# A change to a kernel

A Trainium2 kernel in raw Bass. Each change is traced through the code before it is run; then its result is given, and at the end why.

## The inputs

From the reference program:

~~~python
kernel_name = 'mk_gps_d1_gnn_r8_794c06'
~~~

The reference program's inputs, by name, type and shape:

~~~text
x: float32 [6250, 256]
src: int32 [100000]
dst: int32 [100000]
edge_attr_16: float32 [100000, 16]
edge_attr_4: float32 [100000, 4]
L0_gnn_W_n: float32 [256, 256]
L0_gnn_attn_l: float32 [8, 32, 4]
L0_gnn_attn_r: float32 [8, 32, 4]
L0_gnn_attn_m: float32 [8, 16, 4]
L0_mix_w_qkv: float32 [1536, 256]
L0_mix_w_out: float32 [256, 512]
L0_mix_b_out: float32 [256]
L0_ffn_router_w: float32 [8, 256]
L0_ffn_w1: float32 [8, 682, 256]
L0_ffn_w2: float32 [8, 256, 682]
L0_ffn_w3: float32 [8, 682, 256]
~~~

## The kernel

This version passes the check below. Parts that the changes do not touch are left out, as marked.

~~~python
from contextlib import ExitStack
import numpy as np
import concourse.bass as bass
from concourse import mybir
P = 128
F32 = mybir.dt.float32
I32 = mybir.dt.int32
ALU = mybir.AluOpType
ACT = mybir.ActivationFunctionType
AX = mybir.AxisListType
ds = bass.ds
NODES, DIM = 6250, 256
EDGES, EPRO, TYPES = 100000, 16, 4
GHEADS, GDIM = 8, 32
MHEADS, MDIM = 8, 64
INNER = MHEADS * MDIM
EXPERTS, HID = 8, 682
# ... lines 18 to 20 left out
NT = 2 * -(-NODES // (2 * P))
NP = NT * P
KC = DIM // P
ET = 7
GROUP = ET * P
NG = 4 * -(-EDGES // (4 * GROUP))
# ... lines 27 to 30 left out
HT = GHEADS * TYPES
ROW = DIM + HT
AGG = DIM + GHEADS
HC = 6
HW = -(-HID // HC)
HP = HC * HW
SENT = DIM + 2
BLK = 2 * P
CAP = NP + BLK
NBLK = 2 * -(-((2 * NODES + EXPERTS * (BLK - 1)) // BLK) // 2)
TRASH = float(1 << 20)
def build(nc, x, src, dst, dst_first, dst_last, dst_head, dst_tail, dst_before, dst_after, dst_cols, mask, epro,
# ... lines 43 to 48 left out
    with ExitStack() as ctx:
        ident = ctx.enter_context(nc.sbuf_tensor("ident", [P, P], F32))
        iota_row = ctx.enter_context(nc.sbuf_tensor("iota_row", [P, P], F32))
        iota_col = ctx.enter_context(nc.sbuf_tensor("iota_col", [P, 1], F32))
        zeros = ctx.enter_context(nc.sbuf_tensor("zeros", [P, 512], F32))
# ... lines 54 to 60 left out
def turns(eng, count, last=False):
    def run(body):
        body(0)
        with eng.Fori(1, count - last) as i:
            body(i)
        if last:
            body(count - 1)
    return run
def is_first(i):
    return isinstance(i, int) and i == 0
def tools(nc, ctx, tag):
    def sb(name, shape, dt=F32):
        return ctx.enter_context(nc.sbuf_tensor(f"{tag}_{name}", shape, dt))
    def ps(name):
        return ctx.enter_context(nc.psum_tensor(f"{tag}_{name}", [P, 512], F32))
    taken = []
    ctx.callback(lambda: (nc.clear_and_free_semaphores(taken), nc.all_engine_barrier()))
    def sem(name):
        taken.append(nc.alloc_semaphore(f"{tag}_{name}"))
        return taken[-1]
    passed = sem("passed")
    def hold(eng):
        eng.sem_inc(passed, 1)
    def sems(name, n=2):
        return [sem(f"{name}{j}") for j in range(n)]
    return sb, ps, sem, sems, hold
def constants(nc, ident, iota_row, iota_col, zeros, eps_col):
    with ExitStack() as ctx:
        sb, ps, sem, sems, hold = tools(nc, ctx, "const")
# ... lines 90 to 107 left out
def project_and_mix(nc, x, w_n, w_nT, attn_lr, w_kvT, w_q, w_oT, ident, eps_col, zeros, xnT_d, table, er_table, agg_d, mix):
    WID = DIM + 2 * HT
# ... lines 110 to 112 left out
    TURNS = NT // 2
    with ExitStack() as ctx:
        sb, ps, sem, sems, hold = tools(nc, ctx, "proj")
# ... lines 116 to 122 left out
        xT, proj = sb("xT", [P, 2, KC, P]), sb("proj", [P, 2, WID])
# ... lines 124 to 127 left out
        pT, pP, pdots = ps("T"), [ps("P0"), ps("P1")], ps("dots")
# ... lines 129 to 131 left out
        x_in, stats_ok, mv_ok, sd_ok, rs_ok, xn_ok, turned, xT_ok, projected, proj_ok, stored = (
            sems(n) for n in ("x_in", "stats", "mv", "sd", "rs", "xn", "turned", "xT", "projected", "proj_ok", "stored"))
# ... lines 134 to 139 left out
        def exists(i, b, d):
            return not isinstance(i, int) or 0 <= 2 * i + b + d < NT
# ... lines 142 to 177 left out
        def _(dve):
# ... lines 179 to 219 left out
            w3 = wkv[:, :, :].rearrange("p k (g d) -> p (k g) d", d=MDIM)
# ... lines 221 to 295 left out
        def _(pe):
            def turn_nodes(i, b):
                pe.wait_ge(xn_ok[b], i + 1)
                pe.wait_ge(xT_ok[1 - b], i + b)
                for k in range(KC):
                    last = pe.transpose(pT[:, (b * KC + k) * P:(b * KC + k + 1) * P], xn[:, b, k * P:(k + 1) * P], ident[:, :])
                last.then_inc(turned[b], 1)
            def project(i, b):
                pe.wait_ge(xT_ok[b], i + 1)
                pe.wait_ge(proj_ok[b], i)
                for k in range(KC):
                    last = pe.matmul(pP[b][:, 0:WID], xT[:, b, k, :], wcat[:, k, :], start=(k == 0), stop=(k == KC - 1))
                last.then_inc(projected[b], 1)
            def keys_and_values(i, b):
                pe.wait_ge(kn_ok[b], i)
                pe.wait_ge(vc_ok[b], i)
                for h in range(2):
                    for k in range(KC):
                        last = pe.matmul(pkv[b][h][:, :], xT[:, b, k, :], wkv[:, k, h * INNER:(h + 1) * INNER],
                                         start=(k == 0), stop=(k == KC - 1))
                last.then_inc(kv_ok[b], 1)
            def dots(i, b):
                pe.wait_ge(kn_ok[b], i + 1)
                pe.wait_ge(vc_ok[b], i + 1)
                for q in range(PAIRS):
                    last = pe.matmul(pdots[:, q * P:(q + 1) * P], vc[:, b, q * P:(q + 1) * P],
# ... lines 322 to 324 left out
            for m in range(KC):
                for k in range(KC):
                    last = pe.matmul(pP[0][:, m * 2 * HT:(m + 1) * 2 * HT], wn_T[:, k, m * P:(m + 1) * P],
# ... lines 328 to 353 left out
            for c in range(KC):
                for q in range(PAIRS):
                    last = pe.matmul(pP[c][:, 0:DIM], wq[:, q, c * P:(c + 1) * P], t1[:, q, :],
                                     start=(q == 0), stop=(q == PAIRS - 1))
                last.then_inc(m_done, 1)
def edges(nc, src, dst, dst_first, dst_last, dst_head, dst_tail, dst_before, dst_after, dst_cols, mask, epro, attn_m,
# ... lines 360 to 362 left out
    with ExitStack() as ctx:
        sb, ps, sem, sems, hold = tools(nc, ctx, "edge")
# ... lines 365 to 396 left out
        penx_ok, osum_ok, stored, carry_up = (sems(n) for n in ("penx", "osum", "stored", "carry_up"))
# ... lines 398 to 402 left out
        def after(i, b):
# ... lines 404 to 409 left out
        def _(sp):
# ... lines 411 to 436 left out
            def store(g, c, u):
# ... lines 438 to 440 left out
                sp.wait_ge(stored[1 - c], 16 * (u + c))
                hold(sp)
                sp.dma_start(agg_d[ds(w, P), :], osum[:, c, :]).then_inc(stored[c], 16)
# ... lines 444 to 454 left out
            for c in range(2):
                sp.wait_ge(stored[c], 16 * (NG // 2))
# ... lines 457 to 474 left out
        def _(dve):
# ... lines 476 to 516 left out
            def step(i, b, front, back):
# ... lines 518 to 533 left out
                if front:
                    mk = mask_all[:, ds(g, 1), :, :].rearrange("p o t (h y) -> p (o t) h y", h=1).to_broadcast([P, ET, H, TT])
                    dve.wait_ge(z_ok[c], u + 1)
                    dve.tensor_tensor(z4, z4, mk, ALU.mult).then_inc(zm_ok[c], 1)
# ... lines 538 to 548 left out
                if front:
                    dve.wait_ge(s_ok[c], u + 1)
                    dve.scalar_tensor_tensor(e[:, c, :], e[:, c, :], SLOPE, e[:, c, :], ALU.mult, ALU.max).then_inc(e_ok[c], 1)
                if back:
                    dve.wait_ge(m3_ok[cp], up + 1)
                    dve.tensor_tensor(q[:, cp, :], e[:, cp, :], m3[:, cp, :], ALU.subtract).then_inc(q_ok[cp], 1)
                    dve.tensor_tensor(fd[:, cp, :], pB[0:1, cp * 2 * H:cp * 2 * H + H], m_ht[4][0:1, :, 0], ALU.subtract).then_inc(fd_ok[cp], 1)
# ... lines 556 to 562 left out
                if back:
                    g4 = G[:, bp, :, 0:DIM].rearrange("p t (h d) -> p t h d", h=H)
                    dve.wait_ge(p_ok[bp], ip + 1)
                    dve.tensor_tensor(g4, g4, G[:, bp, :, DIM:AGG].rearrange("p t (h o) -> p t h o", o=1)
                                      .to_broadcast([P, ET, H, GDIM]), ALU.mult).then_inc(msg_ok[bp], 1)
# ... lines 568 to 589 left out
                if back:
# ... lines 591 to 594 left out
                    dve.tensor_tensor(cs[:, cp, 0:DIM].rearrange("p (h d) -> p h d", h=H), pC[0:1, 0:DIM].rearrange("p (h d) -> p h d", h=H),
                                      fac[:, cp, :].rearrange("p (h o) -> p h o", o=1).to_broadcast([1, H, GDIM]), ALU.mult).then_inc(cs_ok[cp], 1)
                    dve.tensor_tensor(cs[:, cp, DIM:AGG], pC[0:1, DIM:AGG], fac[:, cp, :], ALU.mult).then_inc(cs_ok[cp], 1)
# ... lines 598 to 603 left out
        def _(act):
# ... lines 605 to 612 left out
            def spread_penalties(i, b):
                g, c, u = place(i, b)
                act.wait_ge(b_ok[c], u)
                for k, a in enumerate((pen_prev, pen_next)):
                    act.activation(penx[:, c, k, :].rearrange("p (h t) -> p h t", h=H), a[:, ds(g, 1), :].to_broadcast([P, H, ET]),
                                   ACT.Copy).then_inc(penx_ok[c], 1)
            def keep_sums(i, b):
# ... lines 620 to 624 left out
                if not (is_first(i) and b < 2):
                    act.wait_ge(stored[c], 16 * u)
                act.activation(osum[:, c, :], pO[c][:, 0:AGG], ACT.Copy).then_inc(osum_ok[c], 1)
# ... lines 628 to 652 left out
        def _(pe):
            pe.wait_ge(ready, 1)
            pe.wait_ge(small_in, 48)
            def scores(i, b):
# ... lines 657 to 660 left out
                for t in range(ET):
                    last = pe.matmul(pR[c][:, t * HT:(t + 1) * HT], oht[:, c, t * P:(t + 1) * P], erw[:, c, :], start=True, stop=True)
                last.then_inc(r_done[c], 1)
# ... lines 664 to 719 left out
def edges_of_wide_groups(nc, widest, src_all, dst_i, dst_first, rel, span, mask_all, edge_pens, e0, features, erw, pens,
# ... lines 721 to 723 left out
    with ExitStack() as ctx:
        sb, ps, sem, sems, hold = tools(nc, ctx, "wide")
# ... lines 726 to 733 left out
        cleared, loaded, gathered, indexed, edge_scores, spread = (
            sem(n) for n in ("cleared", "loaded", "gathered", "indexed", "edge_scores", "spread"))
        scored, scanned, tails_up, chain_scanned, turned, turned_back, shifted, scaled, weighted, fac_ok, fd_ok = (
            sem(n) for n in ("scored", "scanned", "tails_up", "chain_scanned", "turned", "turned_back", "shifted", "scaled",
                             "weighted", "fac", "fd"))
        messages, carried_ok, oh_ok, moved, summed, kept_ok, last_up, stored, osum_ok = (
            sem(n) for n in ("messages", "carried", "oh", "moved", "summed", "kept", "last_up", "stored", "osum"))
# ... lines 741 to 746 left out
        def _(sp):
            def group(g):
# ... lines 749 to 755 left out
                def window(v, j):
                    sp.wait_ge(osum_ok, v + 1)
                    hold(sp)
                    sp.dma_start(agg_d[ds(w + j * P, P), :], osum[:, 0, :]).then_inc(stored, 16)
                    sp.wait_ge(stored, v * 16 + 16)
# ... lines 761 to 782 left out
        def _(dve):
            def group(g):
# ... lines 785 to 794 left out
                dve.tensor_tensor(z4, z4, mk, ALU.mult).then_inc(scored, 1)
# ... lines 796 to 798 left out
                dve.scalar_tensor_tensor(e[:, :], e[:, :], SLOPE, e[:, :], ALU.mult, ALU.max).then_inc(scored, 1)
# ... lines 800 to 815 left out
                dve.tensor_tensor(turn[:, 0, :], rb[:, 0, 0:P], pens[:, 0, 0, :], ALU.add).then_inc(turned, 1)
                dve.tensor_tensor(turn[:, 1, :], lb[:, 0, 1:P + 1], pens[:, 0, 1, :], ALU.add).then_inc(turned, 1)
# ... lines 818 to 828 left out
                dve.tensor_tensor(e[:, :], e[:, :], m[:, :], ALU.subtract).then_inc(shifted, 1)
                dve.tensor_tensor(fd[:, :], pB[0:1, 0:H], m[0:1, :].rearrange("p (h t) -> p h t", h=H)[:, :, 0],
                                  ALU.subtract).then_inc(fd_ok, 1)
                g4 = G[:, 0, :, 0:DIM].rearrange("p t (h d) -> p t h d", h=H)
                dve.wait_ge(weighted, g + 1)
                dve.tensor_tensor(g4, g4, G[:, 0, :, DIM:AGG].rearrange("p t (h o) -> p t h o", o=1)
                                  .to_broadcast([P, ET, H, GDIM]), ALU.mult).then_inc(messages, 1)
                dve.wait_ge(fac_ok, g + 1)
                dve.wait_ge(kept_ok, g * NWIN)
                dve.tensor_tensor(carried[:, 0:DIM].rearrange("p (h d) -> p h d", h=H), kept[:, 0:DIM].rearrange("p (h d) -> p h d", h=H),
                                  fac[:, :].rearrange("p (h o) -> p h o", o=1).to_broadcast([1, H, GDIM]), ALU.mult).then_inc(carried_ok, 1)
                dve.tensor_tensor(carried[:, DIM:AGG], kept[:, DIM:AGG], fac[:, :], ALU.mult).then_inc(carried_ok, 1)
                dve.wait_ge(carried_ok, 2 * g + 2)
                def window(v, j):
                    dve.wait_ge(oh_ok, 2 * v)
                    if isinstance(j, int):
                        dve.tensor_copy(distance[:, :], rel[:, ds(g, 1), :].rearrange("p o t -> p (o t)")).then_inc(moved, 1)
                        dve.tensor_tensor(to_last[:, :], span[:, ds(g, 1)], iota_col[:, :], ALU.subtract).then_inc(moved, 1)
# ... lines 847 to 872 left out
        def _(act):
            def group(g):
                for k, a in enumerate((pen_prev, pen_next)):
                    act.wait_ge(kept_ok, g * NWIN)
                    act.activation(penx[:, k, :].rearrange("p (h t) -> p h t", h=H), a[:, ds(g, 1), :].to_broadcast([P, H, ET]),
                                   ACT.Copy).then_inc(spread, 1)
# ... lines 879 to 883 left out
                def window(v, j):
                    act.wait_ge(summed, v + 1)
                    act.wait_ge(stored, v * 16)
                    act.activation(osum[:, 0, :], pO[:, 0:AGG], ACT.Copy).then_inc(osum_ok, 1)
# ... lines 888 to 892 left out
        def _(pe):
            def group(g):
# ... lines 895 to 902 left out
                pe.wait_ge(turned, 2 * g + 2)
# ... lines 904 to 924 left out
def feed_forward(nc, x, xnT_d, agg_d, mix, b_out, router, w1T, w3T, w2T, ident, eps_col, zeros, out):
    E = EXPERTS
    sent_d = nc.dram_tensor("rows_by_expert", [E * CAP + BLK, SENT], F32).ap()
    y_d = nc.dram_tensor("expert_outputs", [2 * NP, DIM], F32).ap()
    with ExitStack() as outer:
        counts = outer.enter_context(nc.sbuf_tensor("counts", [P, E], F32))
        x2 = outer.enter_context(nc.sbuf_tensor("x_after_mixing", [P, NT, DIM], F32))
        with ExitStack() as inner:
            xn = inner.enter_context(nc.sbuf_tensor("x_normalised", [P, NT, DIM], F32))
# ... lines 934 to 938 left out
def combine(nc, x, xnT_d, agg_d, mix, b_out, router, ident, eps_col, x2, xn_kept, logits):
    E, TURNS = EXPERTS, NT // 2
    with ExitStack() as ctx:
        sb, ps, sem, sems, hold = tools(nc, ctx, "comb")
        xt, ag, xT = sb("x", [P, 2, DIM]), sb("agg", [P, 2, AGG]), sb("xT", [P, 2, KC * P])
# ... lines 944 to 947 left out
        pm, pT, pl = [ps("m0"), ps("m1")], [ps("T0"), ps("T1")], [ps("l0"), ps("l1")]
        const_in, ones_ok = sem("const_in"), sem("ones")
        tile_in, mixed, turned, xT2_ok, routed, lg_ok, kept = (
            sems(n) for n in ("tile_in", "mixed", "turned", "xT2", "routed", "lg", "kept"))
        den_ok, rden_ok, gr_ok, xa_ok, x2_ok, stats_ok, mv_ok, sd_ok, rs_ok, xn_ok = (
            sems(n) for n in ("den", "rden", "gr", "xa", "x2", "stats", "mv", "sd", "rs", "xn"))
        def other(i, b, d):
            return i + (b + d) // 2, (b + d) % 2
        def exists(i, b, d):
            return not isinstance(i, int) or 0 <= 2 * i + b + d < NT
        block = ctx.enter_context(nc.Block())
        @block.sync
        def _(sp):
            def load(i, b):
# ... lines 962 to 967 left out
                sp.dma_start(xT[:, b, :], xnT_d[ds(t, 1), :, :].rearrange("o p n -> (o p) n")).then_inc(tile_in[b], 16)
# ... lines 969 to 976 left out
        def _(dve):
# ... lines 978 to 983 left out
            def graph_part(i, b):
                dve.wait_ge(rden_ok[b], i + 1)
                dve.tensor_tensor(gr[:, b, :].rearrange("p (h d) -> p h d", h=GHEADS), ag[:, b, 0:DIM].rearrange("p (h d) -> p h d", h=GHEADS),
                                  rden[:, b, :].rearrange("p (h o) -> p h o", o=1).to_broadcast([P, GHEADS, GDIM]), ALU.mult).then_inc(gr_ok[b], 1)
# ... lines 988 to 996 left out
            def _(i):
                for b in range(2):
                    following, more = other(i, b, 1), exists(i, b, 1)
# ... lines 1000 to 1013 left out
                    if more:
                        graph_part(*following)
                    dve.wait_ge(sd_ok[b], i + 1)
                    dve.reciprocal(rs[:, b:b + 1], sd[:, b:b + 1]).then_inc(rs_ok[b], 1)
                    if more:
                        add_graph_part(*following)
                    dve.wait_ge(rs_ok[b], i + 1)
                    dve.wait_ge(turned[b], i)
                    dve.wait_ge(kept[b], i)
                    dve.tensor_scalar(xn[:, b, :], x2_t, mv[:, b, 0:1], rs[:, b:b + 1], ALU.subtract, ALU.mult).then_inc(xn_ok[b], 1)
        @block.scalar
        def _(act):
            def keep_logits(i, b):
                act.wait_ge(routed[b], i + 1)
                act.activation(logits[:, ds(2 * i + b, 1), :].rearrange("p o e -> p (o e)"), pl[b][:, 0:E], ACT.Copy).then_inc(lg_ok[b], 1)
            @turns(act, TURNS)
            def _(i):
                for b in range(2):
                    act.wait_ge(mv_ok[b], i + 1)
                    act.activation(sd[:, b:b + 1], mv[:, b, 1:2], ACT.Sqrt, bias=eps_col[:, 0:1]).then_inc(sd_ok[b], 1)
                    if not (is_first(i) and b == 0):
                        keep_logits(*other(i, b, -1))
                    act.wait_ge(turned[b], i + 1)
                    act.wait_ge(routed[b], i)
                    act.activation(xT2[:, b, :], pT[b][:, 0:KC * P], ACT.Copy).then_inc(xT2_ok[b], 1)
                    act.activation(xn_kept[:, ds(2 * i + b, 1), :].rearrange("p o n -> p (o n)"), xn[:, b, :], ACT.Copy).then_inc(kept[b], 1)
            keep_logits(TURNS - 1, 1)
        @block.tensor
        def _(pe):
            def attention_part(i, b):
                pe.wait_ge(tile_in[b], 48 * i + 48)
                pe.wait_ge(x2_ok[b], i)
                for k in range(KC):
                    pe.matmul(pm[b][:, 0:DIM], xT[:, b, k * P:(k + 1) * P], mix[:, k, :], start=(k == 0), stop=False)
                pe.matmul(pm[b][:, 0:DIM], one_row[:, :], bias[:, :], start=False, stop=True).then_inc(mixed[b], 1)
            def turn_nodes(i, b):
                pe.wait_ge(xn_ok[b], i + 1)
                pe.wait_ge(xT2_ok[b], i)
                for k in range(KC):
                    last = pe.transpose(pT[b][:, k * P:(k + 1) * P], xn[:, b, k * P:(k + 1) * P], ident[:, :])
                last.then_inc(turned[b], 1)
            def expert_logits(i, b):
                pe.wait_ge(xT2_ok[b], i + 1)
                pe.wait_ge(lg_ok[b], i)
                for k in range(KC):
                    last = pe.matmul(pl[b][:, 0:E], xT2[:, b, k * P:(k + 1) * P], rw[:, k, :], start=(k == 0), stop=(k == KC - 1))
                last.then_inc(routed[b], 1)
# ... lines 1061 to 1063 left out
            @turns(pe, TURNS, last=True)
            def _(i):
                for b in range(2):
                    if exists(i, b, 1):
                        attention_part(*other(i, b, 1))
                    if exists(i, b, -1):
                        expert_logits(*other(i, b, -1))
                    turn_nodes(i, b)
            expert_logits(TURNS - 1, 1)
def route(nc, xn, logits, sent_d, counts):
    E, RB = EXPERTS, 5
    with ExitStack() as ctx:
        sb, ps, sem, sems, hold = tools(nc, ctx, "route")
        iota_i, node_i, code = sb("iota_i", [P, E], I32), sb("node_i", [P, NT], I32), sb("code", [P, NT, 2], I32)
# ... lines 1078 to 1084 left out
        top, gates, slot, slot_i = sb("top", [P, 2, NT]), sb("gates", [P, NT, 2]), sb("slot", [P, NT, 2]), sb("slot_i", [P, NT, 2], I32)
        before = [sb("before0", wide), sb("before1", wide)]
        rows, slot_now = sb("rows", [P, RB, 2, SENT]), sb("slot_now", [P, RB, 2], I32)
        p_rank, p_total = ps("rank"), ps("total")
        counted, tri, own, exponents_in, exponents, chosen_ok, ranked, slots_ok, counts_ok = (
            sem(n) for n in ("counted", "tri", "own", "exponents_in", "exponents", "chosen", "ranked", "slots_ok", "counts_ok"))
        rows_ok, sent = sems("rows", RB), sems("sent", RB)
# ... lines 1092 to 1097 left out
        def _(pool):
# ... lines 1099 to 1106 left out
            @turns(pool, NT // RB)
            def _(i):
                for b in range(RB):
                    pool.wait_ge(rows_ok[b], 4 * i + 4)
                    hold(pool)
                    for k in range(2):
                        pool.indirect_dma_start(sent_d, bass.IndirectOffsetOnAxis(slot_now[:, b, k:k + 1], 0), rows[:, b, k, :], None,
                                                bounds_check=E * CAP - 1, oob_is_err=False).then_inc(sent[b], 16)
# ... lines 1115 to 1117 left out
        def _(dve):
# ... lines 1119 to 1125 left out
            dve.tensor_tensor(work[:, :, :], logits[:, :, :], over_experts(tile_max[:, :]), ALU.subtract).then_inc(exponents_in, 1)
# ... lines 1127 to 1129 left out
            then(dve.tensor_scalar(region[:, :], iota_e[:, :], float(CAP), None, ALU.mult))
            then(dve.tensor_scalar(valid[:, :], node_f[:, :], float(NODES), None, ALU.is_lt))
            then(dve.tensor_scalar(past_all[:, :], valid[:, :], -TRASH, TRASH, ALU.mult, ALU.add))
# ... lines 1133 to 1135 left out
            then(dve.tensor_tensor(prob[:, :, :], equal[:, :, :], over_experts(first[:, :]), ALU.mult))
            for k in range(2):
                left = (prob, work)[k]
                then(dve.tensor_reduce(top[:, k, :], left[:, :, :], AX.X, ALU.max))
                then(dve.tensor_tensor(equal[:, :, :], left[:, :, :], over_experts(top[:, k, :]), ALU.is_equal))
                then(dve.scalar_tensor_tensor(index[:, :, :], equal[:, :, :], -float(E), over_nodes(iota_e[:, :]), ALU.mult, ALU.add))
                then(dve.tensor_reduce(first[:, :], index[:, :, :], AX.X, ALU.min))
                then(dve.tensor_tensor(chosen[:, k, :, :], index[:, :, :], over_experts(first[:, :]), ALU.is_equal))
                if k == 0:
                    then(dve.scalar_tensor_tensor(work[:, :, :], chosen[:, 0, :, :], -2.0, prob[:, :, :], ALU.mult, ALU.add))
            then(dve.tensor_tensor(equal[:, :, :], chosen[:, 0, :, :], chosen[:, 1, :, :], ALU.add))
            dve.tensor_tensor(chosen_of[:, :, :], equal[:, :, :], over_experts(valid[:, :]), ALU.mult).then_inc(chosen_ok, 1)
# ... lines 1148 to 1150 left out
            for k in range(2):
                then(dve.tensor_tensor(gates[:, :, k], top[:, k, :], first[:, :], ALU.mult))
# ... lines 1153 to 1162 left out
            for k in range(2):
                then(dve.tensor_tensor(equal[:, :, :], chosen[:, k, :, :], index[:, :, :], ALU.mult))
# ... lines 1165 to 1167 left out
            @turns(dve, NT // RB)
            def _(i):
                for b in range(RB):
                    t = ds(RB * i + b, 1)
                    dve.wait_ge(sent[b], 32 * i)
                    dve.tensor_copy(rows[:, b, :, DIM:DIM + 1].bitcast(I32), code[:, t, :].rearrange("p o (k n) -> p (o k) n", n=1)).then_inc(rows_ok[b], 1)
                    dve.tensor_copy(rows[:, b, :, DIM + 1:SENT], gates[:, t, :].rearrange("p o (k n) -> p (o k) n", n=1)).then_inc(rows_ok[b], 1)
                    dve.tensor_copy(slot_now[:, b, :], slot_i[:, t, :].rearrange("p o k -> p (o k)")).then_inc(rows_ok[b], 1)
        @block.scalar
        def _(act):
            act.wait_ge(exponents_in, 1)
            act.activation(equal[:, :, :], work[:, :, :], ACT.Exp).then_inc(exponents, 1)
            @turns(act, NT // RB)
            def _(i):
                for b in range(RB):
                    act.wait_ge(sent[b], 32 * i)
                    act.activation(rows[:, b, :, 0:DIM], xn[:, ds(RB * i + b, 1), :].to_broadcast([P, 2, DIM]), ACT.Copy).then_inc(rows_ok[b], 1)
        @block.tensor
        def _(pe):
            pe.wait_ge(counted, 5)
            pe.wait_ge(chosen_ok, 1)
            every = chosen_of[:, :, :].rearrange("p t e -> p (t e)")
            pe.matmul(p_total[:, 0:NT * E], ones[:, :], every, start=True, stop=True)
            pe.matmul(p_rank[:, 0:NT * E], upper[:, :], every, start=True, stop=True).then_inc(ranked, 1)
def experts(nc, sent_d, counts, w1T, w3T, w2T, ident, zeros, y_d):
# ... lines 1193 to 1201 stand in the diff
        more, nblk, ends = sb("more", [1, E, J]), sb("nblk", [1, E]), sb("ends", [1, E])
        blk_i, blk_f = sb("blk_i", [1, NBLK], I32), sb("blk_f", [1, NBLK])
        past, which, took, start = sb("past", [1, NBLK, E]), sb("which", [1, NBLK]), sb("took", [1, NBLK, E]), sb("start", [1, NBLK])
        row_f, row0, ex_f = sb("row_f", [1, NBLK]), sb("row0", [1, NBLK]), sb("ex_f", [1, NBLK])
# ... lines 1206 to 1215 stand in the diff
            pool.iota(cap_i[:, :], [[CAP, E]], base=0, channel_multiplier=0).then_inc(counted, 1)
            pool.iota(step_i[:, :], [[BLK, J]], base=0, channel_multiplier=0).then_inc(counted, 1)
            pool.iota(blk_i[:, :], [[1, NBLK]], base=0, channel_multiplier=0).then_inc(counted, 1)
            pool.iota(filler[:, :, DIM:DIM + 1].bitcast(I32), [[0, TB], [0, 1]], base=2 * NP, channel_multiplier=0).then_inc(counted, 1)
            @turns(pool, NBLK // 2)
            def _(i):
                for b in range(2):
# ... lines 1223 to 1229 stand in the diff
        @block.vector
        def _(dve):
            n = 0
            def then(ins, sem=own):
                nonlocal n
                n += 1
                ins.then_inc(own, 1)
                dve.wait_ge(own, n)
            dve.wait_ge(counted, 4)
            then(dve.memset(filler[:, :, 0:DIM], 0.0))
            then(dve.memset(filler[:, :, DIM + 1:SENT], 0.0))
            then(dve.tensor_copy(cap_f[:, :], cap_i[:, :]))
            then(dve.tensor_copy(step_f[:, :], step_i[:, :]))
            then(dve.tensor_copy(blk_f[:, :], blk_i[:, :]))
            then(dve.tensor_copy(fill_i[:, :], counts[0:1, :]))
            then(dve.tensor_tensor(cnt[:, :], counts[0:1, :], cap_f[:, :], ALU.subtract))
            then(dve.tensor_tensor(more[:, :, :], cnt[:, :].rearrange("p (e o) -> p e o", o=1).to_broadcast([1, E, J]),
                                   step_f[:, :].rearrange("p (o j) -> p o j", o=1).to_broadcast([1, E, J]), ALU.is_gt))
            then(dve.tensor_reduce(nblk[:, :], more[:, :, :], AX.X, ALU.add))
            then(dve.tensor_copy(ends[:, :], nblk[:, :]))
            for e in range(1, E):
                then(dve.tensor_tensor(ends[:, e:e + 1], ends[:, e:e + 1], ends[:, e - 1:e], ALU.add))
            then(dve.tensor_tensor(past[:, :, :], blk_f[:, :].rearrange("p (s o) -> p s o", o=1).to_broadcast([1, NBLK, E]),
                                   ends[:, :].rearrange("p (o e) -> p o e", o=1).to_broadcast([1, NBLK, E]), ALU.is_ge))
            then(dve.tensor_reduce(which[:, :], past[:, :, :], AX.X, ALU.add))
            then(dve.tensor_tensor(took[:, :, :], past[:, :, :], nblk[:, :].rearrange("p (o e) -> p o e", o=1).to_broadcast([1, NBLK, E]), ALU.mult))
            then(dve.tensor_reduce(start[:, :], took[:, :, :], AX.X, ALU.add))
            then(dve.tensor_tensor(row0[:, :], blk_f[:, :], start[:, :], ALU.subtract))
            then(dve.tensor_scalar(row0[:, :], row0[:, :], float(BLK), None, ALU.mult))
            then(dve.scalar_tensor_tensor(row_f[:, :], which[:, :], float(CAP), row0[:, :], ALU.mult, ALU.add))
# ... lines 1260 to 1280 stand in the diff
            for e in range(E):
                r0 = sp.value_load(fill_i[0:1, e:e + 1], min_val=0, max_val=E * CAP - BLK)
# ... lines 1283 to 1364 stand in the diff
    steps = [(W * j, W, P) for j in range(whole)]
    steps += [(r // P, 1, min(P, NODES - r)) for r in range(whole * W * P, NODES, P)]
    with ExitStack() as ctx:
        sb, ps, sem, sems, hold = tools(nc, ctx, "fin")
        B = 3
        yt, ys = sb("y", [P, B, W, 2, DIM]), sb("ys", [P, B, W, DIM])
        y_in, sum_ok, done, stored = (sems(n, B) for n in ("y_in", "sum", "done", "stored"))
        block = ctx.enter_context(nc.Block())
        @block.sync
        def _(sp):
            for j, (t, w, n) in enumerate(steps):
                b, u = j % B, j // B
                sp.wait_ge(sum_ok[b], u)
                sp.dma_start(yt[0:n, b, 0:w, :, :], y_d[2 * t * P:2 * (t * P + (w - 1) * P + n), :]
                             .rearrange("(w p k) d -> p w k d", w=w, k=2)).then_inc(y_in[b], 16)
        @block.vector
        def _(dve):
            for j, (t, w, n) in enumerate(steps):
                b, u = j % B, j // B
                dve.wait_ge(y_in[b], 16 * u + 16)
                dve.wait_ge(stored[b], 16 * u)
# ... lines 1386 to 1389 left out
        def _(act):
            for j, (t, w, n) in enumerate(steps):
                b, u = j % B, j // B
                act.wait_ge(done[b], u + 1)
                act.dma_start(out[t * P:t * P + (w - 1) * P + n, :].rearrange("(w p) d -> p w d", w=w), ys[0:n, b, 0:w, :]).then_inc(stored[b], 16)
            for b in range(B):
                act.wait_ge(stored[b], 16 * ((len(steps) + B - 1 - b) // B))
def kernel(**inputs):
# ... lines 1398 to 1406 left out
    before = np.concatenate([np.full(1, -1, dst.dtype), tail[:-1]])
    after = np.concatenate([head[1:], np.full(1, -1, dst.dtype)])
    chain = [rows(v.reshape(NG, P), NG + 2) for v in (head, tail, before, after)]
    first, last = rows(grouped[:, 0, 0], NG + 2)[None], rows(grouped[:, -1, -1], NG + 2)[None]
# ... lines 1411 to 1420 left out
    def hidden_columns(w):
        out = np.zeros((EXPERTS, DIM, HP), w.dtype)
        out[:, :, :HID] = w.transpose(0, 2, 1)
        return out
    w2T = np.zeros((EXPERTS, HP, DIM), np.float32)
    w2T[:, :HID] = a["L0_ffn_w2"].transpose(0, 2, 1)
    arrays = dict(
        x=rows(a["x"], NP), src=src.reshape(NG, P, ET).transpose(1, 0, 2), dst=grouped.transpose(1, 0, 2),
        dst_first=first, dst_last=last, dst_head=chain[0], dst_tail=chain[1], dst_before=chain[2], dst_after=chain[3],
# ... lines 1430 to 1432 left out
        w1T=hidden_columns(a["L0_ffn_w1"]), w3T=hidden_columns(a["L0_ffn_w3"]), w2T=w2T)
# ... lines 1434 to 1440 left out
~~~

## The check

Each version is built for the chip and then run in the instruction-level simulator with its race detector on. The run must end, and the outputs must be finite and agree with the reference within bounds. A version can fail by a data race, a semaphore race, a deadlock, NaN or inf, wrong values, a read of memory that it has not written, or a refusal by the build. The simulator fills memory that was never written with NaN and refuses most reads of bytes that still belong to an earlier tile.

## Change 1, to the kernel above

~~~diff
--- before.py
+++ after.py
@@ -1193,9 +1193,15 @@
     E, TB = EXPERTS, BLK // P
     with ExitStack() as ctx:
         sb, ps, sem, sems, hold = tools(nc, ctx, "ffn")
-        w1, w3, w2 = sb("w1", [P, 2, KC, HP]), sb("w3", [P, 2, KC, HP]), sb("w2", [HW, 2, HC, DIM])
-        xr, xT, y = sb("xr", [P, 2, TB, SENT]), sb("xT", [P, 2, KC, BLK]), sb("y", [P, 2, TB, DIM])
-        s1, h = sb("s1", [HW, 2, 2, BLK]), sb("h", [HW, 3, 2, BLK])
+        F32R = mybir.dt.float32r
+        shapes = ([P, KC, HP], [P, KC, HP], [HW, HC, DIM])
+        w_whole = [sb(f"w_whole{j}", [p, n, m]) for j, (p, n, m) in enumerate(shapes)]
+        w_high = [sb(f"w_high{j}", [p, 2, n, m], F32R) for j, (p, n, m) in enumerate(shapes)]
+        w_low = [sb(f"w_low{j}", [p, 2, n, m], F32R) for j, (p, n, m) in enumerate(shapes)]
+        xr, tags, y = sb("xr", [P, 2, TB, SENT]), sb("tags", [P, 2, TB, 2]), sb("y", [P, 2, TB, DIM])
+        x_high, x_low = sb("x_high", [P, 2, KC, BLK], F32R), sb("x_low", [P, 2, KC, BLK], F32R)
+        s1, h = sb("s1", [HW, 2, 2, BLK]), sb("h", [HW, 2, BLK])
+        h_high, h_low = sb("h_high", [HW, 3, 2, BLK], F32R), sb("h_low", [HW, 3, 2, BLK], F32R)
         J = NP // BLK
         filler = sb("filler", [P, TB, SENT])
         cap_i, cap_f, cnt, step_i, step_f = sb("cap_i", [1, E], I32), sb("cap_f", [1, E]), sb("cnt", [1, E]), sb("step_i", [1, J], I32), sb("step_f", [1, J])
@@ -1206,10 +1212,17 @@
         tab, fill_i, fill_f = sb("tab", [1, 2, NBLK], I32), sb("fill_i", [1, E], I32), sb("fill_f", [1, E])
         ph1, ph3, py, pT = [ps("h1a"), ps("h1b")], [ps("h3a"), ps("h3b")], [ps("ya"), ps("yb")], [ps("Ta"), ps("Tb")]
         counted, own, table_ok, filled = sem("counted"), sem("own"), sem("table_ok"), sem("filled")
-        w_in, x_in, turned, xT_ok, y_up, y_ok, stored = (sems(n) for n in ("w_in", "x_in", "turned", "xT", "y_up", "y", "stored"))
+        x_in, turned, x_high_ok, x_low_ok, tags_ok, y_up, y_ok, stored = (
+            sems(n) for n in ("x_in", "turned", "x_high", "x_low", "tags", "y_up", "y", "stored"))
         h_up, s_ok = sems("h_up"), sems("s")
-        h_ok = sems("h", 3)
-        y_used = sem("y_used")
+        w_in, w_high_ok, w_low_ok, h_ok, h_high_ok, h_low_ok = (sems(n, 3) for n in ("w_in", "w_high", "w_low", "h", "h_high", "h_low"))
+        TURNS = NBLK // 2
+        def banks_of(i, b, g):
+            return (3 * b + g) % 2, 3 * i + (3 * b + g) // 2
+        def following(i, b):
+            return (i, 1) if b == 0 else (i + 1, 0)
+        def exists(i, b):
+            return not isinstance(i, int) or i < TURNS
         block = ctx.enter_context(nc.Block())
         @block.gpsimd
         def _(pool):
@@ -1223,7 +1236,7 @@
                     pool.wait_ge(y_ok[b], TB * i + TB)
                     hold(pool)
                     for tt in range(TB):
-                        pool.indirect_dma_start(y_d, bass.IndirectOffsetOnAxis(xr[:, b, tt, DIM:DIM + 1].bitcast(I32), 0),
+                        pool.indirect_dma_start(y_d, bass.IndirectOffsetOnAxis(tags[:, b, tt, 0:1].bitcast(I32), 0),
                                                 y[:, b, tt, :], None, bounds_check=2 * NODES - 1, oob_is_err=False).then_inc(stored[b], 16)
             for b in range(2):
                 pool.wait_ge(stored[b], 16 * TB * (NBLK // 2))
@@ -1260,21 +1273,44 @@
             then(dve.tensor_scalar(tab[:, 0, :], row_f[:, :], float(E * CAP), None, ALU.min))
             then(dve.tensor_scalar(tab[:, 1, :], which[:, :], float(E - 1), None, ALU.min))
             dve.sem_inc(table_ok, 1)
-            @turns(dve, NBLK // 2)
+            def low_weights(i, b, j):
+                dve.wait_ge(w_high_ok[j], 2 * i + b + 1)
+                dve.tensor_tensor(w_low[j][:, b, :, :], w_whole[j][:, :, :], w_high[j][:, b, :, :].bitcast(F32),
+                                  ALU.subtract).then_inc(w_low_ok[j], 1)
+            def low_rows(i, b):
+                dve.wait_ge(x_high_ok[b], i + 1)
+                dve.tensor_tensor(x_low[:, b, :, :].rearrange("p k n -> p (k n)"), pT[b][:, :],
+                                  x_high[:, b, :, :].rearrange("p k n -> p (k n)").bitcast(F32), ALU.subtract).then_inc(x_low_ok[b], 1)
+            def keep_tags(i, b):
+                dve.wait_ge(x_in[b], 16 * i + 16)
+                dve.wait_ge(stored[b], 16 * TB * i)
+                dve.tensor_copy(tags[:, b, :, :].bitcast(I32), xr[:, b, :, DIM:SENT].bitcast(I32)).then_inc(tags_ok[b], 1)
+            low_rows(0, 0)
+            keep_tags(0, 0)
+            for j in range(3):
+                low_weights(0, 0, j)
+            @turns(dve, TURNS, last=True)
             def _(i):
                 for b in range(2):
-                    s = 2 * i + b
+                    s, after = 2 * i + b, following(i, b)
                     for g in range(3):
-                        q = (3 * b + g) % 2
-                        nq = 3 * i + (3 * b + g) // 2
+                        q, nq = banks_of(i, b, g)
                         dve.wait_ge(s_ok[q], nq + 1)
-                        dve.wait_ge(y_up[1 - b], TB * i + TB * b)
-                        dve.tensor_tensor(h[:, g, :, :].rearrange("p c n -> p (c n)"), s1[:, q, :, :].rearrange("p c n -> p (c n)"),
+                        dve.tensor_tensor(h[:, :, :].rearrange("p c n -> p (c n)"), s1[:, q, :, :].rearrange("p c n -> p (c n)"),
                                           ph3[q][0:HW, :], ALU.mult).then_inc(h_ok[g], 1)
+                        dve.wait_ge(h_high_ok[g], s + 1)
+                        dve.tensor_tensor(h_low[:, g, :, :], h[:, :, :], h_high[:, g, :, :].bitcast(F32), ALU.subtract).then_inc(h_low_ok[g], 1)
+                        if exists(*after):
+                            if g == 1:
+                                low_rows(*after)
+                            if g == 2:
+                                keep_tags(*after)
+                            low_weights(*after, g)
                     dve.wait_ge(stored[b], 16 * TB * i)
                     dve.wait_ge(y_up[b], TB * i + TB)
+                    dve.wait_ge(tags_ok[b], i + 1)
                     for tt in range(TB):
-                        dve.tensor_scalar(y[:, b, tt, :], py[tt][:, 0:DIM], xr[:, b, tt, DIM + 1:SENT], None, ALU.mult).then_inc(y_ok[b], 1)
+                        dve.tensor_scalar(y[:, b, tt, :], py[tt][:, 0:DIM], tags[:, b, tt, 1:2], None, ALU.mult).then_inc(y_ok[b], 1)
         @block.sync
         def _(sp):
             sp.wait_ge(table_ok, 1)
@@ -1283,82 +1319,108 @@
                 sp.dma_start(sent_d[ds(r0, BLK), :].rearrange("(t p) n -> p t n", p=P), filler[:, :, :]).then_inc(filled, 16)
             sp.dma_start(sent_d[E * CAP:E * CAP + BLK, :].rearrange("(t p) n -> p t n", p=P), filler[:, :, :]).then_inc(filled, 16)
             sp.wait_ge(filled, 16 * (E + 1))
-            @turns(sp, NBLK // 2)
+            @turns(sp, TURNS)
             def _(i):
                 for b in range(2):
                     s = 2 * i + b
                     r0 = sp.value_load(tab[0:1, 0, ds(s, 1)], min_val=0, max_val=E * CAP)
                     ex = sp.value_load(tab[0:1, 1, ds(s, 1)], min_val=0, max_val=E - 1)
-                    sp.wait_ge(stored[b], 16 * TB * i)
+                    sp.wait_ge(turned[b], i)
+                    sp.wait_ge(tags_ok[b], i)
                     hold(sp)
                     sp.dma_start(xr[:, b, :, :], sent_d[ds(r0, BLK), :].rearrange("(t p) n -> p t n", p=P)).then_inc(x_in[b], 16)
-                    sp.wait_ge(y_up[b], TB * i)
-                    hold(sp)
-                    for w, wT in ((w1, w1T), (w3, w3T)):
-                        sp.dma_start(w[:, b, :, :], wT[ds(ex, 1), :, :].rearrange("o (k p) n -> p (o k) n", p=P)).then_inc(w_in[b], 16)
-                    sp.dma_start(w2[:, b, :, :], w2T[ds(ex, 1), :, :].rearrange("o (k p) n -> p (o k) n", p=HW)).then_inc(w_in[b], 16)
-            sp.wait_ge(stored[0], 16 * TB * (NBLK // 2))
-            sp.dma_start(xr[:, 0, :, :], sent_d[E * CAP:E * CAP + BLK, :].rearrange("(t p) n -> p t n", p=P)).then_inc(x_in[0], 16)
+                    for j, wT in enumerate((w1T, w3T, w2T)):
+                        sp.wait_ge(w_low_ok[j], s)
+                        hold(sp)
+                        sp.dma_start(w_whole[j][:, :, :], wT[ds(ex, 1), :, :].rearrange("o (k p) n -> p (o k) n", p=(P, P, HW)[j])
+                                     ).then_inc(w_in[j], 16)
         @block.scalar
         def _(act):
-            def transposed(i, b):
+            def high_weights(i, b, j):
+                act.wait_ge(w_in[j], 16 * (2 * i + b) + 16)
+                if not is_first(i):
+                    if j < 2:
+                        q, nq = banks_of(i, b, 2)
+                        act.wait_ge(h_up[q], nq - 2)
+                    else:
+                        act.wait_ge(y_up[b], TB * i)
+                act.activation(w_high[j][:, b, :, :], w_whole[j][:, :, :], ACT.Copy).then_inc(w_high_ok[j], 1)
+            def high_rows(i, b):
                 act.wait_ge(turned[b], i + 1)
-                act.activation(xT[:, b, :, :].rearrange("p k n -> p (k n)"), pT[b][:, :], ACT.Copy).then_inc(xT_ok[b], 1)
-            @turns(act, NBLK // 2)
+                if not is_first(i):
+                    q, nq = banks_of(i, b, 2)
+                    act.wait_ge(h_up[q], nq - 2)
+                act.activation(x_high[:, b, :, :].rearrange("p k n -> p (k n)"), pT[b][:, :], ACT.Copy).then_inc(x_high_ok[b], 1)
+            high_rows(0, 0)
+            for j in range(3):
+                high_weights(0, 0, j)
+            @turns(act, TURNS, last=True)
             def _(i):
                 for b in range(2):
-                    transposed(i, b)
+                    s, after = 2 * i + b, following(i, b)
                     for g in range(3):
-                        q = (3 * b + g) % 2
-                        nq = 3 * i + (3 * b + g) // 2
+                        q, nq = banks_of(i, b, g)
                         act.wait_ge(h_up[q], nq + 1)
                         act.activation(s1[:, q, :, :].rearrange("p c n -> p (c n)"), ph1[q][0:HW, :], ACT.Silu).then_inc(s_ok[q], 1)
+                        act.wait_ge(h_ok[g], s + 1)
+                        act.wait_ge(y_up[1 - b], TB * (i + b))
+                        act.activation(h_high[:, g, :, :], h[:, :, :], ACT.Copy).then_inc(h_high_ok[g], 1)
+                        if exists(*after):
+                            if g == 1:
+                                high_rows(*after)
+                            high_weights(*after, g)
         @block.tensor
         def _(pe):
             def transposes(i, b):
                 pe.wait_ge(x_in[b], 16 * i + 16)
-                pe.wait_ge(xT_ok[b], i)
+                pe.wait_ge(x_low_ok[b], i)
                 for k in range(KC):
                     for tt in range(TB):
                         last = pe.transpose(pT[b][:, k * BLK + tt * P:k * BLK + (tt + 1) * P], xr[:, b, tt, k * P:(k + 1) * P], ident[:, :])
                 last.then_inc(turned[b], 1)
+            def product(out, left, right, start, stop):
+                pe.matmul(out, left[0], right[0], start=start, stop=False)
+                pe.matmul(out, left[0], right[1], start=False, stop=False)
+                return pe.matmul(out, left[1], right[0], start=False, stop=stop)
             def hidden(i, b, g):
-                q = (3 * b + g) % 2
-                for w, p in ((w1, ph1), (w3, ph3)):
+                q, nq = banks_of(i, b, g)
+                for j, p in ((0, ph1), (1, ph3)):
+                    if g == 0:
+                        pe.wait_ge(w_low_ok[j], 2 * i + b + 1)
                     for m in range(2):
                         for k in range(KC):
                             c0 = (2 * g + m) * HW
-                            last = pe.matmul(p[q][0:HW, m * BLK:(m + 1) * BLK], w[:, b, k, c0:c0 + HW], xT[:, b, k, :],
-                                             start=(k == 0), stop=(k == KC - 1))
+                            last = product(p[q][0:HW, m * BLK:(m + 1) * BLK], [w[j][:, b, k, c0:c0 + HW] for w in (w_high, w_low)],
+                                           [a[:, b, k, :] for a in (x_high, x_low)], k == 0, k == KC - 1)
                 last.then_inc(h_up[q], 1)
-            def outputs(s, b, g):
-                pe.wait_ge(h_ok[g], s + 1)
+            def outputs(i, b, g):
+                pe.wait_ge(h_low_ok[g], 2 * i + b + 1)
+                if g == 0:
+                    pe.wait_ge(w_low_ok[2], 2 * i + b + 1)
                 for tt in range(TB):
                     for m in range(2):
-                        last = pe.matmul(py[tt][:, 0:DIM], h[:, g, m, tt * P:(tt + 1) * P], w2[:, b, 2 * g + m, :],
-                                         start=(g == 0 and m == 0), stop=(g == 2 and m == 1))
+                        last = product(py[tt][:, 0:DIM], [a[:, g, m, tt * P:(tt + 1) * P] for a in (h_high, h_low)],
+                                       [w[2][:, b, 2 * g + m, :] for w in (w_high, w_low)], g == 0 and m == 0, g == 2 and m == 1)
                     if g == 2:
                         last.then_inc(y_up[b], 1)
             transposes(0, 0)
-            @turns(pe, NBLK // 2)
+            @turns(pe, TURNS, last=True)
             def _(i):
                 for b in range(2):
                     s = 2 * i + b
-                    pe.wait_ge(w_in[b], 48 * i + 48)
-                    pe.wait_ge(xT_ok[b], i + 1)
+                    pe.wait_ge(x_low_ok[b], i + 1)
                     pe.wait_ge(h_ok[1], s)
                     hidden(i, b, 0)
                     pe.wait_ge(h_ok[2], s)
                     hidden(i, b, 1)
                     pe.wait_ge(y_ok[1 - b], TB * (i + b))
-                    outputs(s, b, 0)
+                    outputs(i, b, 0)
+                    if exists(*following(i, b)):
+                        transposes(*following(i, b))
+                    pe.wait_ge(h_ok[0], s + 1)
                     hidden(i, b, 2)
-                    outputs(s, b, 1)
-                    if b == 0:
-                        transposes(i, 1)
-                    else:
-                        transposes(i + 1, 0)
-                    outputs(s, b, 2)
+                    outputs(i, b, 1)
+                    outputs(i, b, 2)
 def finish(nc, x2, y_d, out):
     W = 4
     whole = NODES // (W * P)
~~~

### Trace

1. The diff in order.
- Buffers: w1/w3/w2 become single `w_whole` plus two-slot float32r `w_high`/`w_low`. `xT` becomes `x_high`/`x_low`, `h` becomes one slot plus three-slot `h_high`/`h_low`, and `tags` is new.
- Semaphores: `w_in`, `w_high_ok`, `w_low_ok`, `h_ok`, `h_high_ok`, `h_low_ok` (3 each); `x_high_ok`, `x_low_ok`, `tags_ok` (2 each). `xT_ok` and `y_used` go. Helpers `banks_of`, `following`, `exists` are new.
- Pool: the scatter offset now comes from `tags`.
- DVE: `low_weights`, `low_rows`, `keep_tags`, a preamble, and a peeled last turn.
- SP: new waits, one weight DMA per j, and the dummy final x load removed.
- ACT: `high_weights`, `high_rows`, `h_high`.
- PE: three-part `product`, next block's transposes moved after `outputs(i, b, 0)`, last turn peeled.

2. Sizes. HW = 114, HP = 684, NT = 50, NP = 6400, NBLK = 56, TURNS = 28, TB = 2. Per partition: w_whole 5472+5472+6144 = 17088; w_high and w_low 34176 each; xr 4128, tags 32, y 4096, x_high+x_low 8192, s1 4096, h 2048, h_high+h_low 12288, filler 2064. The sum is 122384 bytes. The outer x2 adds 51200. Small tables add several KiB (`past` and `took` are 1792 each). The roughly 180 KiB total leaves well over 20 KiB of 208 KiB. The xn of 51200 belongs to `inner`; where experts is called is left out. PSUM stays at ph1, ph3, py, pT, two each: 8 banks.

3. Operands. Each matmul pairs float32r with float32r, in K = 128 or 114, N = 256, output fp32 within one bank. `low_rows` has one PSUM input (`pT[b]`) and one SBUF input, which is legal. Other subtractions use SBUF operands starting at partition 0. The `[P,512]` flattenings agree with KC*BLK. The f32r operands are written as F32R by ACT and DVE. The Trainium skill does not state a rule against that output dtype.

4. Does the int32 copy in `keep_tags` damage a value? The index is at most 12800, exact. The gate's bits lie near 2^30. The Trainium skill says VectorE converts integers through fp32, exact only below 2^24, so at worst the bits round to a multiple of 64, a relative gate error below 1e-5. That is numerically harmless at ordinary bounds.

5. Accuracy of the split: high*high + high*low + low*high drops only low*low, second order. Start is on the first product only and stop on the last. In ph, m = 1's start clears bits after m = 0's group is complete. py's groups sit alone in their banks while hidden and transposes write others. The sums come out complete.

6. `banks_of`: n = 6i+3b+g, q = n%2, nq = n//2. PE reuses ph[q] two steps later. g=0 waits `h_ok[1]` ≥ s, g=1 waits `h_ok[2]` ≥ s, and g=2 waits `h_ok[0], s + 1`; each names step n-2. DVE's h was gated by `s_ok`, so ACT's ph1 read is finished too.

7. Can `w_high[j][:, b]` be overwritten while block s-2 is read? Block (1,0): banks_of(1,0,2) = (0,4), wait `h_up[0]` ≥ 2; block 0's g=2 is n=2, bank 0, second increment. Block (1,1): (1,5), wait `h_up[1]` ≥ 3; block 1's g=2 is n=5, its third increment. A middle block (10,0) waits 31-2 = 29 on bank 0; block (9,0)'s n=56 is increment 29. For j=2, `y_up[b]` ≥ 2i means block (i-1,b) ended. Matmuls complete in order, so this covers all reads. `x_high` uses the same wait. DVE's low writes follow through `w_high_ok`/`x_high_ok`, and its earlier reads precede PE's waits on the low semaphores.

8. `w_whole` has one slot. SP waits `w_low_ok[j]` ≥ s: DVE's read of block s-1 is done, itself behind ACT's read. Only one DMA per w_in[j] is in flight, so 16(s+1) cannot be met early.

9. `xr[b]`: readers are the transposes and `keep_tags`; SP waits `turned[b]` ≥ i and `tags_ok[b]` ≥ i. The Pool no longer reads xr, so the removed `stored` wait is replaced. `tags[b]`: rewritten after `stored[b]` ≥ 32i, which covers both scatters of block (i-1,b). The y multiply waits `tags_ok[b]` ≥ i+1, closing the same-engine read after write, and Pool is behind y_ok.

10. pT[b]: ACT reads, then DVE after `x_high_ok`, so the two do not meet in the bank; PE waits `x_low_ok[b]` ≥ i before rewriting. py: `y_ok[1-b]` ≥ 2(i+b) is block s-1's pair, for i=0,b=1: 2.

11. h slots. `h_high[g]` waits `y_up[1-b]` ≥ 2(i+b), block s-1's outputs; those waited h_low_ok, covering DVE's read. The single `h`: ACT's read closes with DVE's `h_high_ok[g]` wait. DVE's own `h_low` read precedes the next DVE write of h. For g=0 to 1 no semaphore orders that pair; it rests on the queue. The Trainium skill calls VectorE strict FIFO, with a next op starting after the pipe drains if held, and its warning concerns read-after-write. An earlier streaming read against a later full-pipeline write at the same addresses stays ahead, since both walk the same order at no more than one pass. s1[q] is reused after ACT itself waited h_ok of n-1.

12. Deadlock, start. SP loads x0 and w0, x1, then waits for w_low. PE transposes block 0; ACT does high_rows and three weights; DVE does low_rows, keep_tags, three low_weights. PE then runs hidden 0 and 1.
Block s: ACT g=0 gives s1, DVE h, ACT h_high, DVE h_low; PE outputs 0 needs w_low_ok[2] from DVE at the end of s-1 and y_ok of s-1, both earlier in DVE order. PE then transposes s+1, whose x was issued after w2 of s, itself needing only w_low of s-1. ACT at g=1 waits `turned`, which PE reaches without anything later from ACT: outputs 0 needs only h_low[0]. PE hidden 2 needs h_ok[0]. ACT's g=2 work waits block s-1's y_up. DVE's order mirrors ACT's (rows, then weights). No cycle appears.

13. Last turn. body(27), b=1 gives following (28,0), exists false in PE, ACT and DVE alike. SP loads exactly 56 blocks, so the removed dummy load is no longer needed. In the loop, i reaches 26 and following (27,0) is real.

14. Weighing: every producer count matches its waits, and space and banks fit. The riskiest new access is the two-slot weight rewrite two blocks later, closed by `act.wait_ge(h_up[q], nq - 2)` and `act.wait_ge(y_up[b], TB * i)`. The remaining doubts are the single `h` and float32r acceptance. The forecast is a pass.

Verdict before the run: it passes the check (chance of passing: 77 in 100).

### Result

The version failed with a data race.

~~~text
RaceCondition: Single-core race (core 0)
WRITE(ffn_h) without proper synchronization with prior op READ(ffn_h) which is DVE instruction #3647, but this WRITE is only synchronized with DVE instructions through #3646.
Prior Instruction I-4528 : DVE TensorTensor wait:S[ffn_h_high0]>=1 out=[dt.float32r@ffn_h_low_set:[[1536, 114], [1, 512]]] in=[dt.float32@ffn_h_set:[[512, 114], [1, 512]], dt.float32@ffn_h_high_set:[[1536, 114], [1, 512]]] op=AluOpType.subtract  update:S[ffn_h_low0]++1
Current Instruction I-4532 : DVE TensorTensor wait:S[ffn_s1]>=1 out=[dt.float32@ffn_h_set:[[512, 114], [1, 512]]] in=[dt.float32@ffn_s1_set+512:[[1024, 114], [1, 512]], dt.float32@ffn_h3b_set:[[512, 114], [1, 512]]] op=AluOpType.mult  update:S[ffn_h1]++1
~~~

## Trying a fix

The message's prior operation, I-4528, is DVE #3647: the group-0 subtraction into `h_low`, which reads `h` and then increments `h_low0`. The current one, I-4532, is the group-1 product, which writes `h` again behind `wait:S[ffn_s1]>=1`; DVE is synchronized only through #3646. Change 1 cut `h` from three slots to one. Step 11 noticed the pair but let queue order stand for a semaphore. `h_high_ok[0]` covers ACT's read, not DVE's own later read, and `s_ok` does not cover it either. Groups 1 to 2 have the same gap; from group 2 to the next block, `y_up[b]` already orders the read through PE. The product needs the previous subtraction's completion: `h_low_ok[g - 1]` at `s + 1`, or for group 0 `h_low_ok[2]` at `s`. Waiting there keeps the single slot.

~~~diff
--- before.py
+++ after.py
@@ -1297,4 +1297,5 @@
                         q, nq = banks_of(i, b, g)
                         dve.wait_ge(s_ok[q], nq + 1)
+                        dve.wait_ge(h_low_ok[(g - 1) % 3], s + min(g, 1))
                         dve.tensor_tensor(h[:, :, :].rearrange("p c n -> p (c n)"), s1[:, q, :, :].rearrange("p c n -> p (c n)"),
                                           ph3[q][0:HW, :], ALU.mult).then_inc(h_ok[g], 1)
~~~

Each write of `h` now follows completion of the preceding `h_low` subtraction. The counts are `h_low_ok[0]` and `h_low_ok[1]` at `s + 1`, and `h_low_ok[2]` at `s`, zero for the first block. All awaited increments come from earlier DVE instructions, so no deadlock cycle is added, and no space is used. Other slot reuses recount as closed through PE, ACT or DMA waits. The remaining risk is a later fault that the race hid, such as float32r values or tag handling; a pass is likely. Chance of passing: 85 in 100.

The patched version passed the check.

The run confirms the added wait, which puts completion of each subtraction before the next write of `h`; the patched version was not run on a chip. This cures the reported fault and keeps the single slot. For group 0 the wait repeats order that `y_up[b]` supplies. Two slots of `h` chosen by `g % 2` look workable from the code, but were not run.

## Why change 1 failed

The deciding rule, that DVE program order does not count as completion, comes from the message. In the starting kernel `h` had three slots and no DVE reader; PE's reads were covered by `dve.wait_ge(y_up[1 - b], TB * i + TB * b)`.

Chip harm is unsettled. The Trainium skill calls VectorE's queue strict FIFO, its measured same-engine hazard is read-after-write, and it says a next op that is not held starts earlier.

The trace in hindsight. Step 11 went wrong. It found the pair, "For g=0 to 1 no semaphore orders that pair; it rests on the queue", then closed it because an earlier read "stays ahead". That assumed the race check accepts DVE issue order as completion.

The printed code argued otherwise. `then` increments `own` and waits after each DVE instruction, and the new y multiply waits `tags_ok[b]` on DVE's own copy, which step 9 itself noted.

Step 11 also missed g=1 to g=2: `hidden(i, b, 2)` follows `outputs(i, b, 0)` but precedes `outputs(i, b, 1)`, so `s_ok` does not imply `h_low_ok[1]` either. The patched version waits there too.

Step 14 listed "the single `h`" as a remaining doubt yet forecast a pass, and its claim that every count matches passed over the missing wait. The byte sum of step 2 recounts correctly.

To carry over. When a change cuts a buffer's slots or adds a reader on the engine that rewrites it, look for a semaphore path from that read to the next write for each trip; this check does not take DVE program order as one.
